# Perceiver network: context cross-attention, Mamba state-space scan, ternary feed-forward layers

A Trainium2 kernel in Tile, and a series of changes to it. Each change is traced through the code, then its result is given.

`x_all` runs the context cross-attention as units of batch, head and key split: `x_ks` forms keys, scores, running maxima and exponentials, `x_av` multiplies the exponentials by V tiles from `x_v`, and `x_wo` projects the normalised result. Most matrix products on this path split operands into float32r high and low parts and add three products in PSUM, while some V blocks use plain fp32. Weight preparation in `prep` and the later layers run as side generators advanced between attention steps, with split weights kept in DRAM scratch tiles. Tiles come from tagged pools with fixed slot counts, and tracked reads and writes of each tile order the DMA queues, TensorE, ScalarE, VectorE and GpSimd. For the last group the attention pools are closed and the remaining layers run from larger tail pools.

## The inputs

The reference program's inputs, by name, type and shape:

~~~text
x: float32 [8, 64, 512]
ctx_4096: float32 [8, 1601, 512]
L0_xattn_Wq: float32 [512, 4096]
L0_xattn_bq: float32 [4096]
L0_xattn_Wkv: float32 [512, 2048]
L0_xattn_bkv: float32 [2048]
L0_xattn_Wo: float32 [4096, 512]
L0_xattn_bo: float32 [512]
L0_attn_W_in: float32 [2048, 512]
L0_attn_conv_w: float32 [1024, 4]
L0_attn_conv_b: float32 [1024]
L0_attn_W_x: float32 [64, 1024]
L0_attn_W_dt: float32 [1024, 32]
L0_attn_b_dt: float32 [1024]
L0_attn_A_log: float32 [1024, 16]
L0_attn_D: float32 [1024]
L0_attn_W_out: float32 [512, 1024]
L0_ffn_weight: float32 [512, 512]
L0_ffn_bias: float32 [512]
L1_attn_wq: float32 [512, 512]
L1_attn_wk: float32 [512, 512]
L1_attn_wv: float32 [512, 512]
L1_attn_wo: float32 [512, 512]
L1_ffn_w_gate: float32 [8, 170, 64]
L1_ffn_w_up: float32 [8, 170, 64]
L1_ffn_w_down: float32 [8, 64, 170]
~~~

## The kernel

This version passes the check below. Parts that the changes do not touch are left out, as marked.

~~~python
from contextlib import ExitStack
import concourse.bass as bass
import concourse.tile as tile
from concourse import bass_isa, mybir
from concourse.masks import make_identity
from concourse._compat import with_exitstack
FP = mybir.dt.float32
FR = mybir.dt.float32r
AF = mybir.ActivationFunctionType
ALU = mybir.AluOpType
AX = mybir.AxisListType
PSUM = bass.MemoryType.PSUM
DRAM = bass.MemoryType.DRAM
P = 128
D = 512
NC = 4
T = 64
LK = 1601
LP = 1602
NKV = 8
G = 4
NT = 13
TAIL = LK - 12 * P
BLK = [(0, 256), (256, 256), (512, 256), (768, 256), (1024, 256), (1280, 322)]
SPLITS = [[0, 1, 2], [3, 4, 5]]
DIN = 1024
NCH = 8
NST = 16
HO = 1360
H8 = 170
NDN = 11
ISC = 128.0 ** -0.5
LAST_STAGE = 6
WOB = 4
KVB, OB = 4, 1
HILO = (0, 3)
VB, VRB, PHB = 4, 2, 1
BUFS = {"a2": 4, "lv": 3, "bc": 1, "xpad": 1, "b2": 6, "b4": 3, "w2": 4, "xr": 3}
BUFS_TAIL = {"a2": 6, "lv": 3, "du": 2, "bc": 2, "xpad": 4, "s4": 5, "da": 2, "kb": 2, "b2": 8, "b4": 3, "w2": 12, "xr": 3}
def tiles_of(split):
    out = []
    for k in SPLITS[split]:
        out += [2 * k, 2 * k + 1]
        if k == 5:
            out.append(12)
    return out
def rows_of(t):
    return TAIL if t == 12 else P
class Kernel:
    def __init__(self, ctx, tc, ins, out):
        self.ctx, self.tc, self.nc = ctx, tc, tc.nc
        self.i = ins
        self.out = out
        self.B = ins["x"].shape[0] // T
        self.n = 0
    def nm(self, s):
        self.n += 1
        return f"{s}_{self.n}"
    def sb(self, tag, shape, dt=FP, bufs=None, pool=None):
        if pool is None:
            pool, bufs = self.cp, bufs or self.bufs.get(tag)
        return pool.tile(shape, dt, name=self.nm(tag), tag=tag, bufs=bufs)
    def split(self, hi, lo, src, bias=None, eng=None):
        nc = self.nc
        eng = eng or nc.vector
        if bias is None:
            nc.scalar.copy(hi, src)
            eng.tensor_tensor(lo, src, hi.bitcast(FP), ALU.subtract)
        else:
            nc.scalar.activation(hi, src, AF.Identity, bias=bias)
            eng.scalar_tensor_tensor(lo, src, bias, hi.bitcast(FP), ALU.add, ALU.subtract)
    def rsqrt(self, out, v, eps, scale, pool, shape):
        nc = self.nc
        big = shape[1] > 1
# ... lines 75 to 86 left out
    def recip(self, out, w):
        nc = self.nc
        nc.scalar.activation(out, w, AF.Ln)
        nc.scalar.activation(out, out, AF.Exp, scale=-1.0)
        nc.vector.tensor_tensor(w, w, out, ALU.mult)
        nc.vector.scalar_tensor_tensor(out, w, 2.0, out, ALU.subtract, ALU.mult, reverse0=True)
    def layernorm(self, out, x, n, pool):
        nc = self.nc
        st = self.sb("ln_st", [P, 6], pool=pool)
        mv = self.sb("ln_mv", [P, 2], pool=pool)
        rs = self.sb("ln_rs", [P, 1], pool=pool)
        nc.vector.bn_stats(st[:n], x)
        nc.vector.bn_aggr(mv[:n], st[:n])
        self.rsqrt(rs[:n], mv[:n, 1:2], self.eps5, 1.0, pool, [n, 1])
        nc.vector.tensor_scalar(out, x, mv[:n, 0:1], rs[:n], ALU.subtract, ALU.mult)
    def consts(self):
        nc, i = self.nc, self.i
        c = self.ctx.enter_context(self.tc.tile_pool(name="const", bufs=1))
        self.c = c
        self.ident = c.tile([P, P], FP, name="ident")
        make_identity(nc, self.ident)
        self.eps5 = c.tile([P, 1], FP, name="eps5")
        nc.gpsimd.memset(self.eps5, 1e-5)
        self.eps6 = c.tile([P, 1], FP, name="eps6")
        nc.gpsimd.memset(self.eps6, 1e-6)
        def ld(name, shape):
            t = c.tile(shape, FP, name="c_" + name)
            nc.sync.dma_start(out=t, in_=i[name])
            return t
        self.bq = ld("bq", [P, 32])
        self.bk = ld("bk", [P, NKV])
        self.bv = ld("bv", [P, NKV])
    def consts2(self):
        nc, i = self.nc, self.i
        c = self.c
        def ld(name, shape):
            t = c.tile(shape, FP, name="c_" + name)
            nc.sync.dma_start(out=t, in_=i[name])
            return t
        self.cw = ld("conv_w", [P, NCH, 4])
        self.cb = ld("conv_b", [P, NCH])
        self.bdt = ld("b_dt", [P, NCH])
        self.A = ld("A_log", [P, NCH, NST])
        self.Dp = ld("Dp", [P, NCH])
        self.sgn_in = ld("sgn_in", [P, NC, 8])
        self.sgn_dn = ld("sgn_dn", [P, NDN, 8])
        self.rot = ld("rot", [P, 3])
        self.causal = ld("causal", [P, T])
        self.hmask = ld("hmask", [P, 8])
        self.rblk = ld("rblk", [64, 64])
        self.rmean = ld("rmean", [64, 1])
        nc.scalar.activation(self.A, self.A, AF.Exp)
        nc.vector.tensor_scalar(self.A, self.A, -1.0, None, ALU.mult)
    def scratch(self):
        d = self.ctx.enter_context(self.tc.tile_pool(name="scr", bufs=1, space=DRAM))
        self.d = d
        def t(name, shape):
            return d.tile(shape, FP, name="d_" + name)
        B = self.B
        self.wk_s = [t(f"wk{k}", [P, 2, NC, P]) for k in range(NKV)]
        self.wv_s = [t(f"wv{k}", [P, 2, NC, 256]) for k in range(NKV // 2)]
        self.q_s = [t(f"q{k}", [B, P, 2, G, T]) for k in range(NKV)]
        self.wout_s = [t(f"wout{h}", [P, 2, D]) for h in range(NCH)]
        self.wat_s = [[t(f"wat{m}_{c}", [P, 2, D]) for c in range(NC)] for m in range(4)]
        self.ffn_s = [t(f"ffn{c}", [P, D]) for c in range(NC)]
        self.gu_s = [[t(f"gu{m}_{c}", [P, HO]) for c in range(NC)] for m in range(2)]
        self.dn_s = [t(f"dn{c}", [P, D]) for c in range(NDN)]
        self.bc_s = [t(f"bc{g}", [32, P]) for g in range(B // 2)]
    def q_ln(self, p):
        nc, i = self.nc, self.i
        self.qp = p
        NQ = self.B * T
        self.qT = p.tile([P, 2, NC, NQ], FR, name="q_lnT", bufs=1)
# ... lines 160 to 170 left out
    def q_split(self, src, w):
        nc, p = self.nc, self.qp
        t = self.sb("q_w", [P, NC, w], pool=p, bufs=2)
        nc.sync.dma_start(out=t, in_=src)
        h = self.sb("q_wh", [P, 2, NC, w], FR, pool=p, bufs=2)
        self.split(h[:, 0], h[:, 1], t)
        return h
    def q_head(self, kv):
        nc, i, p = self.nc, self.i, self.qp
        NQ = self.B * T
        nc.sync.dma_start(out=self.wk_s[kv], in_=self.q_split(i["Wk"][kv], P).bitcast(FP))
        for gh in range(2):
            wh = self.q_split(i["Wq"][kv, :, :, gh * 256 : (gh + 1) * 256], 256)
            qt = [self.sb("q_t", [P, self.B, 2, T], FR, pool=p, bufs=3) for _ in range(2)]
            for g in range(2):
                ps = self.acc()
                k = 0
                for c in range(NC):
                    for a, b in ((0, 0), (0, 1), (1, 0)):
                        nc.tensor.matmul(
                            ps[:, :NQ], lhsT=wh[:, a, c, g * P : (g + 1) * P], rhs=self.qT[:, b, c, :], start=k == 0, stop=k == 11
                        )
                        k += 1
                psv = ps[:, :NQ].rearrange("p (b t) -> p b t", t=T)
                h = kv * G + gh * 2 + g
                self.split(qt[0][:, :, g, :], qt[1][:, :, g, :], psv, bias=self.bq[:, h : h + 1])
                yield 2.6
            for hl in range(2):
                nc.sync.dma_start(
                    out=self.q_s[kv][:, :, hl, 2 * gh : 2 * gh + 2].rearrange("b p g t -> p b (g t)"),
                    in_=qt[hl].rearrange("p b g t -> p b (g t)").bitcast(FP),
                )
        if kv % 2 == 0:
            nc.sync.dma_start(out=self.wv_s[kv // 2], in_=self.q_split(i["Wv"][kv // 2], 256).bitcast(FP))
    def x_ctx(self, b, k):
        nc = self.nc
        o, w = BLK[k]
        if k == 5:
            t = self.sb("cxt", [P, 2, NC, 322], FR, pool=self.xp, bufs=1)
        else:
            t = self.sb("cxb", [P, 2, NC, 256], FR, pool=self.xp, bufs=5)
        for c in range(NC):
            st = self.sb("cst", [P, 322], pool=self.xp, bufs=3)
            nc.sync.dma_start(out=st[:, :w], in_=self.i["ctxT"][b, c, :, o : o + w])
            self.split(t[:, 0, c, :], t[:, 1, c, :], st[:, :w], eng=nc.gpsimd)
        self.ctxb[(b, k)] = t
    def x_v(self, b, j, ts):
        nc = self.nc
        if j not in self.wv_t:
            w = self.sb("wv", [P, 2, NC, 256], FR, pool=self.xp, bufs=1)
            nc.sync.dma_start(out=w.bitcast(FP), in_=self.wv_s[j])
            self.wv_t = {j: w}
        w = self.wv_t[j]
        for tp in ts:
            ps = self.px.tile([P, 2, 256], FP, name=self.nm("v_ps"), tag="kv", bufs=KVB)
            exact = tp[0] // 2 in HILO
            if exact:
                vt = self.sb("vr", [P, 2, 2, 256], FR, pool=self.xp, bufs=VRB)
            else:
                vt = self.sb("v", [P, 2, 256], pool=self.xp, bufs=VB)
            for u, t in enumerate(tp):
                blk, o = (5, 256) if t == 12 else (t // 2, (t % 2) * P)
                r = rows_of(t)
                cx = self.ctxb[(b, blk)]
                k = 0
                for c in range(NC):
                    for a, m in ((0, 0), (0, 1), (1, 0)):
                        nc.tensor.matmul(ps[:r, u], lhsT=cx[:, a, c, o : o + r], rhs=w[:, m, c, :], start=k == 0, stop=k == 11)
                        k += 1
                self.v[(b, j, t)] = vt[:, :, u] if exact else vt[:, u]
                if u < len(tp) - 1:
                    yield 1.28
            if exact:
                self.split(vt[:, 0], vt[:, 1], ps)
            else:
                nc.scalar.copy(vt[:r, : len(tp)], ps[:r, : len(tp)])
            yield 1.28
    def x_ks(self, b, i, s):
        nc = self.nc
        if s == 0:
            w = self.sb("wk", [P, 2, NC, P], FR, pool=self.xp, bufs=2)
            nc.sync.dma_start(out=w.bitcast(FP), in_=self.wk_s[i])
            q = self.sb("q", [P, 2, 256], FR, pool=self.xp, bufs=2)
            nc.sync.dma_start(out=q.bitcast(FP), in_=self.q_s[i][b].rearrange("p l g t -> p l (g t)"))
            self.wq[(b, i)] = (w, q)
        w, q = self.wq[(b, i)]
        ts = tiles_of(s)
        S = self.sb("S", [P, 7, 256], pool=self.xp, bufs=2)
        def kblock(blk):
            wd = BLK[blk][1]
            cx = self.ctxb[(b, blk)]
            ps = self.px.tile([P, D], FP, name=self.nm("k_ps"), tag="kv", bufs=KVB)
            k = 0
            for c in range(NC):
                for a, m in ((0, 0), (0, 1), (1, 0)):
                    nc.tensor.matmul(ps[:, :wd], lhsT=w[:, a, c, :], rhs=cx[:, m, c, :], start=k == 0, stop=k == 11)
                    k += 1
            kt = self.sb("kt", [P, 2, 322], FR, pool=self.xp, bufs=3)
            self.split(kt[:, 0, :wd], kt[:, 1, :wd], ps[:, :wd], bias=self.bk[:, i : i + 1])
            return kt
        def sblock(blk, kt, n):
            for g in [(0, 1)] + ([(2,)] if blk == 5 else []):
                sp = self.px.tile([P, 2, 256], FP, name=self.nm("s_ps"), tag="kv", bufs=KVB)
                r = P
                for gi, u in enumerate(g):
                    r = rows_of(2 * blk + u)
                    for k, (a, m) in enumerate(((0, 0), (0, 1), (1, 0))):
                        nc.tensor.matmul(sp[:r, gi, :], lhsT=kt[:, a, u * P : u * P + r], rhs=q[:, m, :], start=k == 0, stop=k == 2)
                nc.scalar.copy(S[:r, n : n + len(g), :], sp[:r, : len(g), :])
                n += len(g)
        blks = SPLITS[s]
        kt = kblock(blks[0])
        for n, blk in enumerate(blks):
            yield 1.3
            kn = kblock(blks[n + 1]) if n + 1 < len(blks) else None
            sblock(blk, kt, 2 * n)
            kt = kn
            yield 0.65
        nf = len([t for t in ts if t != 12])
        mx = self.sb("mx", [P, 256], pool=self.xp, bufs=1)
        nc.vector.tensor_reduce(mx, S[:, :nf, :].rearrange("p n q -> p q n"), AX.X, ALU.max)
        if nf < len(ts):
            nc.vector.tensor_tensor(mx[:TAIL], mx[:TAIL], S[:TAIL, nf, :], ALU.max)
        if s > 0:
            nc.vector.tensor_tensor(mx, mx, self.M[(b, i, s - 1)], ALU.max)
        M = self.sb("M", [P, 256], pool=self.xp, bufs=4)
        nc.gpsimd.partition_all_reduce(M, mx, P, bass_isa.ReduceOp.max)
        self.M[(b, i, s)] = M
        if s > 0:
            e = self.M[(b, i, s - 1)]
            nc.vector.tensor_tensor(e, e, M, ALU.subtract)
            nc.scalar.activation(e, e, AF.Exp, scale=ISC)
            self.e[(b, i, s)] = e
        hl = {}
        for n0 in range(0, len(ts), 2):
            n1 = min(n0 + 2, len(ts))
            r = rows_of(ts[n1 - 1])
            m = n1 - n0
            sv = S[:r, n0:n1, :]
            nc.vector.tensor_tensor(sv, sv, M[:r, None, :].to_broadcast([r, m, 256]), ALU.subtract)
            nc.scalar.activation(sv, sv, AF.Exp, scale=ISC)
            if ts[n0] // 2 in HILO:
                hl[n0] = self.sb("ph", [P, 2, 2, 256], FR, pool=self.xp, bufs=PHB)
                self.split(hl[n0][:, 0], hl[n0][:, 1], sv, eng=nc.gpsimd)
        ss = self.sb("ss", [P, 256], pool=self.xp, bufs=3)
        nc.vector.tensor_reduce(ss, S[:, :nf, :].rearrange("p n q -> p q n"), AX.X, ALU.add)
        if nf < len(ts):
            nc.vector.tensor_tensor(ss[:TAIL], ss[:TAIL], S[:TAIL, nf, :], ALU.add)
        if s > 0:
            t = self.ss[(b, i, s - 1)]
            nc.gpsimd.tensor_tensor(t, t, self.e[(b, i, s)], ALU.mult)
            nc.gpsimd.tensor_tensor(ss, ss, t, ALU.add)
        self.ss[(b, i, s)] = ss
        self.pt[(b, i, s)] = (S, hl)
        yield 0.01
    def x_av(self, b, i, s):
        nc = self.nc
        ts = tiles_of(s)
        po = self.px.tile([P, 256], FP, name=self.nm("o_ps"), tag="o", bufs=OB)
        j, hc = i // 2, (i % 2) * P
        S, hl = self.pt[(b, i, s)]
        mm = []
        for n, t in enumerate(ts):
            r = rows_of(t)
            v = self.v[(b, j, t)]
            if n // 2 * 2 in hl:
                p = hl[n // 2 * 2]
                mm += [(1, v[:, a, hc : hc + P], p[:, m, n % 2]) for a, m in ((0, 0), (1, 0), (0, 1))]
            else:
                mm.append((0, v[:r, hc : hc + P], S[:r, n]))
        mm.sort(key=lambda m: m[0])
        for k, (_, v, x) in enumerate(mm):
            nc.tensor.matmul(po, lhsT=v, rhs=x, start=k == 0, stop=k == len(mm) - 1)
        yield 0.43 * len(ts)
        if s == 0:
            oa = self.sb("oA", [P, 256], pool=self.xp, bufs=2)
            nc.scalar.copy(oa, po)
            self.oa[(b, i)] = oa
        else:
            oa, e = self.oa[(b, i)], self.e[(b, i, s)]
            R, r = self.M[(b, i, s)], self.ss[(b, i, s)]
            nc.gpsimd.partition_all_reduce(R, self.ss[(b, i, s)], P, bass_isa.ReduceOp.add)
            nc.gpsimd.tensor_tensor(oa, oa, e, ALU.mult)
            nc.vector.tensor_tensor(oa, po, oa, ALU.add)
            self.recip(r, R)
            nc.vector.tensor_tensor(oa, oa, r, ALU.mult)
            ot = self.sb("ot", [P, 256], pool=self.xp, bufs=2)
            nc.scalar.activation(ot, oa, AF.Identity, bias=self.bv[:, i : i + 1])
            self.ot[(b, i)] = ot
            yield 0.01
    def x_wo(self, b, j):
        nc = self.nc
        q0, n = self.place[b]
        if j == 0 and q0 == 0:
            x = self.xw.tile([P, D], FP, name=self.nm("x1"), tag="x1")
            self.x1[b] = x
            nc.sync.dma_start(out=x[:n], in_=self.i["x"][b * T : b * T + n, :])
            bo = self.sb("wo", [P, D], pool=self.xp, bufs=WOB)
            nc.sync.dma_start(out=bo, in_=self.i["bo"])
            nc.gpsimd.tensor_tensor(x[:n], x[:n], bo[:n], ALU.add)
        x = self.x1[b - q0 // T][q0 : q0 + T]
        ps = self.acc()
        for h in range(2 * G):
            w = self.sb("wo", [P, D], pool=self.xp, bufs=WOB)
            nc.sync.dma_start(out=w, in_=self.i["Wo"][2 * j * G + h])
            ot = self.ot[(b, 2 * j + h // G)]
            r0 = (h % 2) * T
            nc.tensor.matmul(ps[r0 : r0 + T], lhsT=ot[:, (h % G) * T : (h % G + 1) * T], rhs=w, start=h < 2, stop=h >= 2 * G - 2)
            if h % 2:
                yield 0.85
        t = self.sb("wo", [P, D], pool=self.xp, bufs=WOB)[q0 : q0 + T]
        o0 = T - q0
        nc.scalar.copy(t, ps[o0 : o0 + T])
        nc.vector.tensor_tensor(x, ps[q0 : q0 + T], x, ALU.add)
        nc.vector.tensor_tensor(x, x, t, ALU.add)
        yield 0.01
    def x_all(self, batches):
# ... lines 388 to 394 left out
        def need(b, s):
            for k in SPLITS[s]:
                if (b, k) not in self.ctxb:
                    self.x_ctx(b, k)
        def ks(u):
            need(u[0], u[2])
            for c in self.x_ks(*u):
                yield c, None
        def v(pr, ts):
            need(pr[0], 1 if ts[0][0] >= 6 else 0)
            for c in self.x_v(pr[0], pr[1], ts):
                yield c, None
        def q(kv):
            if kv < NKV:
                for _ in self.q_head(kv):
                    yield 0, None
# ... lines 411 to 414 left out
        wo = None
        for n, u in enumerate(units):
            if n + 1 < len(units):
                yield from ks(units[n + 1])
            if wo:
# ... lines 420 to 424 left out
            for c in self.x_av(*u):
                yield c, None
            pr, ts = vwork[n]
            if pr is not None:
                yield from v(pr, ts)
            if n < 16 and n % 2 == 1:
                yield from q(n // 2 + 2)
# ... lines 432 to 436 left out
    def prep(self):
        nc, i = self.nc, self.i
        self.consts2()
        def hilo(src, dst):
            w = self.sb("b2", [P, D])
            nc.sync.dma_start(out=w, in_=src)
            t = self.sb("b4", [P, 2, D], FR)
            self.split(t[:, 0], t[:, 1], w, eng=nc.gpsimd)
            nc.sync.dma_start(out=dst, in_=t.bitcast(FP))
        for h in range(NCH):
            hilo(i["W_outT"][h], self.wout_s[h])
            yield 1.5
        acc = self.sb("pf_acc", [P, 2, NC])
        fw = []
        for c in range(NC):
            w = self.sb("b2", [P, D])
            nc.sync.dma_start(out=w, in_=i["ffnT"][c])
            pos = self.sb("b2", [P, D])
            nc.vector.tensor_scalar(pos, w, 0.5, None, ALU.is_gt)
            nt = self.sb("b2", [P, D])
            nc.vector.scalar_tensor_tensor(nt, w, -0.5, pos, ALU.is_lt, ALU.subtract)
            t = self.sb("b4", [P, 2, D], FR)
            nc.scalar.activation(t[:, 0], nt, AF.Copy, scale=-1.0)
            nc.sync.dma_start(out=self.ffn_s[c], in_=t[:, 0].bitcast(FP))
            m = self.sb("b2", [P, D])
            nc.vector.tensor_tensor(m, t[:, 0].bitcast(FP), w, ALU.mult)
            nc.vector.tensor_reduce(acc[:, 0, c : c + 1], m, AX.X, ALU.add)
            nc.vector.tensor_reduce(acc[:, 1, c : c + 1], nt, AX.X, ALU.add, apply_absolute_value=True)
            yield 3
        tot = self.sb("pf_tot", [P, 2])
        nc.vector.tensor_reduce(tot, acc, AX.X, ALU.add)
        al = self.sb("pf_all", [P, 2])
        nc.gpsimd.partition_all_reduce(al, tot, P, bass_isa.ReduceOp.add)
        self.s_ffn = self.c.tile([P, 1], FP, name="s_ffn")
        d = self.sb("pf_d", [P, 2])
# ... lines 472 to 482 left out
        sums = self.sb("po_s", [P, 4])
        for m, name in enumerate(("w_gate", "w_up", "w_down")):
            for hf in range(2):
                w = self.sb("b2", [P, D])
                nc.sync.dma_start(out=w[:, :340], in_=i[name][:, hf * 340 : (hf + 1) * 340])
                r = self.sb("po_r", [P, 2])
                nc.vector.tensor_reduce(r[:, hf : hf + 1], w[:, :340], AX.X, ALU.add, apply_absolute_value=True)
                if hf == 0:
                    nc.vector.tensor_copy(sums[:, m : m + 1], r[:, 0:1])
                else:
                    nc.vector.tensor_tensor(sums[:, m : m + 1], sums[:, m : m + 1], r[:, 1:2], ALU.add)
        self.oct = self.c.tile([P, 3], FP, name="s_oct")
        self.othr = self.c.tile([P, 2, 3], FP, name="s_othr")
        nc.gpsimd.partition_all_reduce(self.oct, sums[:, :3], P, bass_isa.ReduceOp.add)
        nc.vector.tensor_scalar(self.oct, self.oct, 1.0 / (8 * H8 * 64), None, ALU.mult)
        nc.vector.tensor_scalar(self.othr[:, 0], self.oct, 0.5, None, ALU.mult)
        nc.vector.tensor_scalar(self.othr[:, 1], self.oct, -0.5, None, ALU.mult)
        yield 1
        def tern(m, src, sgn, dst, w, ko):
            wt = self.sb("b2", [P, D])
            nc.sync.dma_start(out=wt[:, :w], in_=src)
            pos = self.sb("b2", [P, D])
            nc.vector.tensor_scalar(pos[:, :w], wt[:, :w], self.othr[:, 0, m : m + 1], None, ALU.is_gt)
            nc.vector.scalar_tensor_tensor(pos[:, :w], wt[:, :w], self.othr[:, 1, m : m + 1], pos[:, :w], ALU.is_lt, ALU.subtract)
            t = self.sb("b2", [P, D], FR)
            o = ko[1]
            nk = w // o
            nc.gpsimd.tensor_tensor(
                t[:, :w].rearrange("p (k o) -> p k o", o=o),
                pos[:, :w].rearrange("p (k o) -> p k o", o=o),
                sgn[:, :, None].to_broadcast([P, nk, o]),
                ALU.mult,
            )
            nc.sync.dma_start(out=dst, in_=t[:, :w].bitcast(FP))
        for m, name in enumerate(("gateM", "upM")):
            for c in range(NC):
                for k in range(0, 8, 2):
# ... lines 520 to 522 left out
        for c in range(NDN):
            tern(2, i["downM"][c], self.sgn_dn[:, c, :], self.dn_s[c], D, (8, 64))
            yield 2
    def lnT(self, x, n, hl=True, tg="b2"):
        ln = self.sb(tg, [P, D])
        self.layernorm(ln, x, P, self.cp)
        return self.trT(ln, n, hl, tg)
    def trT(self, ln, n, hl=True, tg="b2"):
        nc = self.nc
        tp = self.acc().rearrange("p (c t) -> p c t", t=P)
        for c in range(NC):
            nc.tensor.transpose(tp[:, c, :], ln[:, c * P : (c + 1) * P], self.ident)
        if hl:
            r = self.sb("b4", [P, 2, NC, P], FR)
            self.split(r[:, 0], r[:, 1], tp)
            return lambda c, a: r[:, a, c, :]
        r = self.sb(tg, [P, NC, P], FP)
        nc.scalar.copy(r, tp)
        return lambda c, a: r[:, c, :]
    def acc(self):
        return self.pc.tile([P, D], FP, name=self.nm("acc"), tag="acc", bufs=self.accb)
    def silu(self, x, e, r):
        nc = self.nc
        nc.scalar.activation(e, x, AF.Exp, scale=-1.0)
        nc.vector.tensor_scalar(e, e, 1.0, 1e38, ALU.add, ALU.min)
        self.recip(r, e)
        nc.vector.tensor_tensor(x, x, r, ALU.mult)
    def lin(self, lt, wts, N=D, exact=False, tg="w2"):
        ps = self.acc()[:, :N]
        for c, w in enumerate(wts):
            self.mm3(ps, lambda a: lt(c, a), w, N, c == 0, c == len(wts) - 1, exact, tg)
        return ps
    def mm3(self, ps, lhsT, wt, N, start, stop, exact=False, tg="w2"):
        nc = self.nc
        if exact:
# ... lines 558 to 576 left out
        def ffn(x, xo):
            ps = self.lin(self.lnT(x, n), self.ffn_s, exact=True)
            yield 6
            fb = self.sb("b2", [P, D])
            nc.sync.dma_start(out=fb, in_=i["ffn_b"])
            nc.gpsimd.tensor_tensor(fb, fb, x, ALU.add)
            nc.vector.scalar_tensor_tensor(xo, ps, self.s_ffn, fb, ALU.mult, ALU.add)
            yield 3
# ... lines 585 to 596 left out
    def mamba(self, gi, x, xo):
# ... lines 598 to 601 left out
        def proj(m):
            w = self.sb(self.tw, [P, NC, P])
            nc.sync.dma_start(out=w, in_=i["W_inT"][m])
            ps = self.acc()
            for k in range(NC):
                nc.tensor.matmul(ps[:, :P], lhsT=w[:, k, :], rhs=lt(k, 0), start=k == 0, stop=k == NC - 1)
            return ps[:, :P].rearrange("p (b t) -> p b t", t=T)
        def gate(c, z):
            nc.scalar.copy(z[:, c % 4], proj(NCH + c))
            if c % 4 == 3:
                self.silu(z, self.sb("a2", [P, 4, 2, T]), self.sb("a2", [P, 4, 2, T]))
# ... lines 613 to 660 left out
        HS = self.hs
        nh = NST // HS
        dus = None if tail else self.sb("lv", [P, NCH, 2, T])
        def bcast(sh):
            bc = self.sb("bc", [P, 2, HS, 2, T])
            for a in range(2):
                r = a * NST + sh * HS
                nc.sync.dma_start(
                    out=bc[:, a].rearrange("p s b t -> p (s b t)"),
                    in_=self.bc_s[gi][r : r + HS].rearrange("r t -> (r t)")[None, :].to_broadcast([P, HS * P]),
                )
            return bc
        def scan(c, sh, bc):
            da = self.sb(self.td, [P, HS, 2, T])
            for s in range(HS):
                k = sh * HS + s
                nc.scalar.activation(da[:, s], dt[:, c], AF.Exp, scale=self.A[:, c, k : k + 1])
            nc.gpsimd.memset(da[:, :, :, 0:1], 0.0)
            du = self.sb("du", [P, 2, T]) if tail else dus[:, c]
            if tail or sh == 0:
                nc.gpsimd.tensor_tensor(du, dt[:, c], u[:, c], ALU.mult)
            h = self.sb(self.ts, [P, HS, 2, T])
            nc.gpsimd.tensor_tensor(h, bc[:, 0], du[:, None].to_broadcast([P, HS, 2, T]), ALU.mult)
            hf, df = h.rearrange("p s b t -> p (s b t)"), da.rearrange("p s b t -> p (s b t)")
            nc.vector.tensor_tensor_scan(hf, df, hf, 0.0, ALU.mult, ALU.add)
            (nc.gpsimd if c % 2 and not tail else nc.vector).tensor_tensor(h, h, bc[:, 1], ALU.mult)
            return h, da[:, 0]
        wps = None
        if tail:
            bcs = [bcast(sh) for sh in range(nh)]
            wps = self.acc()
            yps = {}
            def finish(c):
                uc = u[:, c]
                nc.vector.scalar_tensor_tensor(uc, uc, self.Dp[:, c : c + 1], yps[c][:, :P].rearrange("p (b t) -> p b t", t=T), ALU.mult, ALU.add)
                nc.vector.tensor_tensor(uc, uc, z[:, c], ALU.mult)
                self.mamba_out(c, uc, wps)
            for c in range(NCH):
                yps[c] = self.acc()
                for sh in range(nh):
                    h, _ = scan(c, sh, bcs[sh])
                    for s in range(HS):
                        k = sh * HS + s
                        nc.tensor.matmul(yps[c][:, :P], lhsT=self.ident, rhs=h[:, s].rearrange("p b t -> p (b t)"), start=k == 0, stop=k == NST - 1)
                if c:
                    finish(c - 1)
                yield 15
            finish(NCH - 1)
        else:
            for sh in range(nh):
                bc = bcast(sh)
                for c in range(NCH):
                    h, y = scan(c, sh, bc)
                    nc.vector.tensor_reduce(y.rearrange("p b t -> p (b t)"), h.rearrange("p s b t -> p (b t) s"), AX.X, ALU.add)
                    nc.vector.scalar_tensor_tensor(u[:, c], u[:, c], self.Dp[:, c : c + 1] if sh == 0 else 1.0, y, ALU.mult, ALU.add)
                    yield 16.0 / nh
            wps = self.acc()
            for c in range(NCH):
                if c % 4 == 0:
                    z = self.sb("a2", [P, 4, 2, T])
                gate(c, z)
                yield 0.8
                if c % 4 == 3:
                    uc = u[:, c - 3 : c + 1]
                    nc.vector.tensor_tensor(uc, uc, z, ALU.mult)
                    for k in range(c - 3, c + 1):
                        self.mamba_out(k, u[:, k], wps)
                        yield 1
        nc.vector.tensor_tensor(xo, wps, x, ALU.add)
    def mamba_out(self, c, uc, ps):
        yt = self.sb("a2", [P, 2, P], FR)
        self.split(yt[:, 0, :], yt[:, 1, :], uc.rearrange("p b t -> p (b t)"))
        self.mm3(ps, lambda a: yt[:, a, :], self.wout_s[c], D, c == 0, c == NCH - 1, tg=self.t4)
    def softplus(self, x, shape):
        nc = self.nc
        z = self.sb("a2", shape)
        w = self.sb("a2", shape)
        l = self.sb("a2", shape)
        q = self.sb("a2", shape) if self.tail else w
        nc.scalar.activation(z, x, AF.Abs)
        nc.scalar.activation(z, z, AF.Exp, scale=-1.0)
        nc.vector.tensor_scalar(w, z, 1.0, None, ALU.add)
        nc.scalar.activation(l, w, AF.Ln)
        nc.vector.scalar_tensor_tensor(w, w, -1.0, z, ALU.add, ALU.subtract)
        nc.vector.tensor_tensor(l, l, w, ALU.subtract)
        nc.gpsimd.tensor_scalar(q, z, 1.0 / 3.0, -0.5, ALU.mult, ALU.add)
        nc.gpsimd.tensor_tensor(q, q, z, ALU.mult)
        nc.gpsimd.tensor_scalar(q, q, 1.0, None, ALU.add)
        nc.gpsimd.tensor_tensor(q, q, z, ALU.mult)
        nc.vector.tensor_tensor(q, q, l, ALU.subtract)
        nc.vector.scalar_tensor_tensor(q, z, 2e-3, q, ALU.is_lt, ALU.mult)
        nc.vector.tensor_tensor(l, l, q, ALU.add)
        nc.vector.scalar_tensor_tensor(x, x, 0.0, l, ALU.max, ALU.add)
    def xattn1(self, bs, x, xo):
        nc, i = self.nc, self.i
        lt = self.lnT(x, P, hl=False)
        GW = [(0, 256), (0, 256), (1, 256), (1, 256), (2, 192), (2, 192), (2, 194)]
        SW = [512, 512, 577]
        TS = ((0, 4), (4, 8), (8, NT))
        def scores(k, b):
            q0 = k * T
            if self.tail:
                s = self.sb("bc", [T, LP])
                S = [s[:, :512], s[:, 512:1024], s[:, 1024:]]
            else:
                S = [self.sb("b2", [T, 512]), self.sb("b2", [T, 512]), self.sb("b2", [T, 578])]
            o = 0
            for m, w in GW:
                ps = self.acc()
                cx = self.sb(self.tc4, [P, NC, 256])
                nc.sync.dma_start(out=cx[:, :, :w], in_=i["ctxT"][b, :, :, o : o + w].rearrange("c p k -> p c k"))
                for c in range(2):
                    for half in range(2):
                        nc.tensor.matmul(
                            ps[half * T : half * T + T, :w], lhsT=lt(2 * half + c, 0)[:, q0 : q0 + T], rhs=cx[:, 2 * half + c, :w], start=c == 0, stop=c == 1
                        )
# ... lines 777 to 925 left out
        def lins(o, w):
            gu = []
            for m in range(2):
                ps = self.lin(lt, [g[:, o : o + w] for g in self.gu_s[m]], N=w, exact=True)
                t = self.sb("b2", [P, D])
                nc.scalar.activation(t[:, :w], ps, AF.Copy, scale=self.oct[:, m : m + 1])
                gu.append(t)
                yield 2
            gus[o] = gu
# ... lines 935 to 960 left out
    def setup(self, **env):
        self.__dict__.update(env)
    def run(self):
# ... lines 964 to 966 left out
        self.pc = ctx.enter_context(tc.tile_pool(name="pc", bufs=2, space=PSUM))
        xctx = ctx.enter_context(ExitStack())
        self.px = xctx.enter_context(tc.tile_pool(name="px", bufs=2, space=PSUM))
        self.consts()
        self.scratch()
        self.xw = ctx.enter_context(tc.tile_pool(name="xw", bufs=2))
        self.xp = xctx.enter_context(tc.tile_pool(name="xp", bufs=2))
        qctx = ctx.enter_context(ExitStack())
        self.q_ln(qctx.enter_context(tc.tile_pool(name="qp", bufs=2, side="right")))
        B = self.B
# ... lines 977 to 983 left out
        def start(gen, now, cost, end):
            env = {k: getattr(self, k) for k in ENV}
            side.append({"gen": gen, "cost": cost, "got": 0.0, "t0": now, "end": end, "env": env})
# ... lines 987 to 1003 left out
        for cost, fin in self.x_all(list(range(B))):
            xdone += cost
            advance(xdone / X_COST)
            if fin == 0:
                qctx.close()
                self.cp = ctx.enter_context(tc.tile_pool(name="cp", bufs=2, side="right"))
                start(self.prep(), xdone / X_COST, PREP_COST, PREP_END)
            if fin is not None and gi < len(groups) and groups[gi][-1] == fin:
                g = groups[gi]
                now = xdone / X_COST
                last = gi == len(groups) - 1
                if last:
                    xctx.close()
                    self.pc = ctx.enter_context(tc.tile_pool(name="pt", bufs=3, space=PSUM))
                    self.cp = ctx.enter_context(tc.tile_pool(name="tp", bufs=2))
                    self.setup(bufs=BUFS_TAIL, accb=5, hs=8, tail=True, ahead=2, **TAGS_TAIL)
                start(self.chain(gi, g), now, CHAIN_COST, now + SPAN[gi])
                if last:
                    side.insert(0, side.pop())
# ... lines 1023 to 1026 left out
TAGS = {"tw": "a2", "ts": "a2", "td": "a2", "tc4": "b4", "tk": "b2", "t4": "w2", "tl": "b2", "tn": "w2"}
TAGS_TAIL = {"tw": "w2", "ts": "s4", "td": "da", "tc4": "s4", "tk": "kb", "t4": "s4", "tl": "lv", "tn": "a2"}
ENV = ("cp", "pc", "bufs", "accb", "hs", "tail", "ahead", *TAGS)
GROUPS = {8: [2, 2, 2, 2], 2: [2]}
SPAN = [3.0, 3.0, 3.0, 0.2]
PREP_END = 2.2
X_COST = 236.0
PREP_COST = 120.0
PRINT_COST = False
CHAIN_COST = 377.0
@with_exitstack
def perceiver_kernel(ctx: ExitStack, tc: tile.TileContext, ins, out: bass.AP):
    Kernel(ctx, tc, ins, out).run()
def _oct():
    import numpy as np
    triples = [(1, 2, 3), (1, 4, 5), (1, 7, 6), (2, 4, 6), (2, 5, 7), (3, 4, 7), (3, 6, 5)]
    J = np.zeros((8, 8), np.int64)
    S = np.zeros((8, 8), np.float32)
    def put(j, i, k, s):
        J[i, k], S[i, k] = j, s
# ... lines 1047 to 1051 left out
    for a, b, c in triples:
        for x, y, z in ((a, b, c), (b, c, a), (c, a, b)):
            put(x, y, z, 1.0)
            put(y, x, z, -1.0)
    return J, S
def _layout(inp):
    import numpy as np
    f = np.float32
    B = inp["x"].shape[0]
# ... lines 1061 to 1089 left out
    J, S = _oct()
# ... lines 1091 to 1104 left out
    t = np.tile(np.arange(T, dtype=f), 2)
    r["rot"] = np.stack([np.cos(t), -np.sin(t), np.sin(t)], axis=1).astype(f)
    q = np.tile(np.arange(T), 2)[:, None]
# ... lines 1108 to 1113 left out
def kernel(**inputs):
# ... lines 1115 to 1121 left out
    for name, a in _layout({k: _np.asarray(v) for k, v in inputs.items()}).items():
        arrays[f"in_{name}_dram"] = a
        ins[name] = nc.dram_tensor(f"in_{name}_dram", a.shape, _mybir.dt.from_np(a.dtype), kind="ExternalInput").ap()
    B = inputs["x"].shape[0]
    out = nc.dram_tensor("out_0_dram", (B * T, D), _mybir.dt.from_np(_np.dtype("float32")), kind="ExternalOutput").ap()
# ... lines 1127 to 1131 left out
~~~

## The check

Each version is built for the chip and then run in the instruction-level simulator with its race detector on. The run must end, and the outputs must be finite and agree with the reference within bounds. A version can fail by a data race (a PSUM bank conflict among them), a semaphore race, a deadlock, NaN or inf, wrong values, a read of memory that it has not written, or a refusal by the build. The simulator fills memory that was never written with NaN and refuses most reads of bytes that still belong to an earlier tile. Tile gives a tile its slot at its first write; tiles of one tag take their slots in the order in which the code first writes them, while other ready work may be reordered; a deadlock over slots is found when the kernel is built.

## Change 1, to the kernel above

This one passes the check and is taken as given; some later changes start from it.

~~~diff
--- before.py
+++ after.py
@@ -1032,7 +1032,7 @@
 PREP_END = 2.2
 X_COST = 236.0
 PREP_COST = 120.0
-PRINT_COST = False
+PRINT_COST = True
 CHAIN_COST = 377.0
 @with_exitstack
 def perceiver_kernel(ctx: ExitStack, tc: tile.TileContext, ins, out: bass.AP):
~~~

## Change 2, to the kernel above

~~~diff
--- before.py
+++ after.py
@@ -33,8 +33,6 @@
 LAST_STAGE = 6
 WOB = 4
 KVB, OB = 4, 1
-HILO = (0, 3)
-VB, VRB, PHB = 4, 2, 1
 BUFS = {"a2": 4, "lv": 3, "bc": 1, "xpad": 1, "b2": 6, "b4": 3, "w2": 4, "xr": 3}
 BUFS_TAIL = {"a2": 6, "lv": 3, "du": 2, "bc": 2, "xpad": 4, "s4": 5, "da": 2, "kb": 2, "b2": 8, "b4": 3, "w2": 12, "xr": 3}
 def tiles_of(split):
@@ -126,7 +124,7 @@
         self.cw = ld("conv_w", [P, NCH, 4])
         self.cb = ld("conv_b", [P, NCH])
         self.bdt = ld("b_dt", [P, NCH])
-        self.A = ld("A_log", [P, NCH, NST])
+        alog = ld("A_log", [P, NCH, NST])
         self.Dp = ld("Dp", [P, NCH])
         self.sgn_in = ld("sgn_in", [P, NC, 8])
         self.sgn_dn = ld("sgn_dn", [P, NDN, 8])
@@ -135,7 +133,8 @@
         self.hmask = ld("hmask", [P, 8])
         self.rblk = ld("rblk", [64, 64])
         self.rmean = ld("rmean", [64, 1])
-        nc.scalar.activation(self.A, self.A, AF.Exp)
+        self.A = c.tile([P, NCH, NST], FP, name="c_A")
+        nc.scalar.activation(self.A, alog, AF.Exp)
         nc.vector.tensor_scalar(self.A, self.A, -1.0, None, ALU.mult)
     def scratch(self):
         d = self.ctx.enter_context(self.tc.tile_pool(name="scr", bufs=1, space=DRAM))
@@ -209,8 +208,10 @@
             t = self.sb("cxt", [P, 2, NC, 322], FR, pool=self.xp, bufs=1)
         else:
             t = self.sb("cxb", [P, 2, NC, 256], FR, pool=self.xp, bufs=5)
+            if k == 0:
+                nc.gpsimd.memset(t.bitcast(FP), 0.0)
         for c in range(NC):
-            st = self.sb("cst", [P, 322], pool=self.xp, bufs=3)
+            st = self.sb("cst", [P, 322], pool=self.xp, bufs=2)
             nc.sync.dma_start(out=st[:, :w], in_=self.i["ctxT"][b, c, :, o : o + w])
             self.split(t[:, 0, c, :], t[:, 1, c, :], st[:, :w], eng=nc.gpsimd)
         self.ctxb[(b, k)] = t
@@ -223,11 +224,7 @@
         w = self.wv_t[j]
         for tp in ts:
             ps = self.px.tile([P, 2, 256], FP, name=self.nm("v_ps"), tag="kv", bufs=KVB)
-            exact = tp[0] // 2 in HILO
-            if exact:
-                vt = self.sb("vr", [P, 2, 2, 256], FR, pool=self.xp, bufs=VRB)
-            else:
-                vt = self.sb("v", [P, 2, 256], pool=self.xp, bufs=VB)
+            vt = self.sb("v", [P, 2, 256], pool=self.xp, bufs=7)
             for u, t in enumerate(tp):
                 blk, o = (5, 256) if t == 12 else (t // 2, (t % 2) * P)
                 r = rows_of(t)
@@ -237,13 +234,10 @@
                     for a, m in ((0, 0), (0, 1), (1, 0)):
                         nc.tensor.matmul(ps[:r, u], lhsT=cx[:, a, c, o : o + r], rhs=w[:, m, c, :], start=k == 0, stop=k == 11)
                         k += 1
-                self.v[(b, j, t)] = vt[:, :, u] if exact else vt[:, u]
+                self.v[(b, j, t)] = vt[:, u]
                 if u < len(tp) - 1:
                     yield 1.28
-            if exact:
-                self.split(vt[:, 0], vt[:, 1], ps)
-            else:
-                nc.scalar.copy(vt[:r, : len(tp)], ps[:r, : len(tp)])
+            nc.scalar.copy(vt[:r, : len(tp)], ps[:r, : len(tp)])
             yield 1.28
     def x_ks(self, b, i, s):
         nc = self.nc
@@ -301,7 +295,6 @@
             nc.vector.tensor_tensor(e, e, M, ALU.subtract)
             nc.scalar.activation(e, e, AF.Exp, scale=ISC)
             self.e[(b, i, s)] = e
-        hl = {}
         for n0 in range(0, len(ts), 2):
             n1 = min(n0 + 2, len(ts))
             r = rows_of(ts[n1 - 1])
@@ -309,9 +302,7 @@
             sv = S[:r, n0:n1, :]
             nc.vector.tensor_tensor(sv, sv, M[:r, None, :].to_broadcast([r, m, 256]), ALU.subtract)
             nc.scalar.activation(sv, sv, AF.Exp, scale=ISC)
-            if ts[n0] // 2 in HILO:
-                hl[n0] = self.sb("ph", [P, 2, 2, 256], FR, pool=self.xp, bufs=PHB)
-                self.split(hl[n0][:, 0], hl[n0][:, 1], sv, eng=nc.gpsimd)
+        self.pt[(b, i, s)] = S
         ss = self.sb("ss", [P, 256], pool=self.xp, bufs=3)
         nc.vector.tensor_reduce(ss, S[:, :nf, :].rearrange("p n q -> p q n"), AX.X, ALU.add)
         if nf < len(ts):
@@ -321,26 +312,16 @@
             nc.gpsimd.tensor_tensor(t, t, self.e[(b, i, s)], ALU.mult)
             nc.gpsimd.tensor_tensor(ss, ss, t, ALU.add)
         self.ss[(b, i, s)] = ss
-        self.pt[(b, i, s)] = (S, hl)
         yield 0.01
     def x_av(self, b, i, s):
         nc = self.nc
         ts = tiles_of(s)
         po = self.px.tile([P, 256], FP, name=self.nm("o_ps"), tag="o", bufs=OB)
         j, hc = i // 2, (i % 2) * P
-        S, hl = self.pt[(b, i, s)]
-        mm = []
+        S = self.pt[(b, i, s)]
         for n, t in enumerate(ts):
             r = rows_of(t)
-            v = self.v[(b, j, t)]
-            if n // 2 * 2 in hl:
-                p = hl[n // 2 * 2]
-                mm += [(1, v[:, a, hc : hc + P], p[:, m, n % 2]) for a, m in ((0, 0), (1, 0), (0, 1))]
-            else:
-                mm.append((0, v[:r, hc : hc + P], S[:r, n]))
-        mm.sort(key=lambda m: m[0])
-        for k, (_, v, x) in enumerate(mm):
-            nc.tensor.matmul(po, lhsT=v, rhs=x, start=k == 0, stop=k == len(mm) - 1)
+            nc.tensor.matmul(po, lhsT=self.v[(b, j, t)][:r, hc : hc + P], rhs=S[:r, n], start=n == 0, stop=n == len(ts) - 1)
         yield 0.43 * len(ts)
         if s == 0:
             oa = self.sb("oA", [P, 256], pool=self.xp, bufs=2)
@@ -684,7 +665,7 @@
             hf, df = h.rearrange("p s b t -> p (s b t)"), da.rearrange("p s b t -> p (s b t)")
             nc.vector.tensor_tensor_scan(hf, df, hf, 0.0, ALU.mult, ALU.add)
             (nc.gpsimd if c % 2 and not tail else nc.vector).tensor_tensor(h, h, bc[:, 1], ALU.mult)
-            return h, da[:, 0]
+            return h
         wps = None
         if tail:
             bcs = [bcast(sh) for sh in range(nh)]
@@ -698,7 +679,7 @@
             for c in range(NCH):
                 yps[c] = self.acc()
                 for sh in range(nh):
-                    h, _ = scan(c, sh, bcs[sh])
+                    h = scan(c, sh, bcs[sh])
                     for s in range(HS):
                         k = sh * HS + s
                         nc.tensor.matmul(yps[c][:, :P], lhsT=self.ident, rhs=h[:, s].rearrange("p b t -> p (b t)"), start=k == 0, stop=k == NST - 1)
@@ -710,7 +691,8 @@
             for sh in range(nh):
                 bc = bcast(sh)
                 for c in range(NCH):
-                    h, y = scan(c, sh, bc)
+                    h = scan(c, sh, bc)
+                    y = self.sb("y", [P, 2, T], bufs=1)
                     nc.vector.tensor_reduce(y.rearrange("p b t -> p (b t)"), h.rearrange("p s b t -> p (b t) s"), AX.X, ALU.add)
                     nc.vector.scalar_tensor_tensor(u[:, c], u[:, c], self.Dp[:, c : c + 1] if sh == 0 else 1.0, y, ALU.mult, ALU.add)
                     yield 16.0 / nh
~~~

The change drops the high/low path for V and the probabilities, gives `v` seven slots and `cst` two, adds separate tiles for `self.A` and `y`, and zeroes block 0's `cxb`. Two things are to be checked: whether seven `v` slots cover every tile `x_av` must still read when `x_v` writes another, and whether the `memset` of `cxb` lands before the `split` writes to that tile.

One `(b, j)` has thirteen key tiles, and a `vt` of `[P, 2, 256]` takes the two of one block, with tile 12 alone, so `x_v` makes seven tiles. Their readers are the `x_av` calls of heads `2j` and `2j + 1`; the diff moves no call. The kernel above carries the same sequence on four `v` and two `vr` slots, six tiles held at most. Seven slots hold every such set, and a whole `(b, j)`.

`nc.gpsimd.memset(t.bitcast(FP), 0.0)` is the first write of block 0's tile and takes the slot. The four `split` calls then write `t[:, 0, c, :]` on ScalarE and `t[:, 1, c, :]` on GpSimd: 2 × 4 × 256 columns, the whole tile. Each is a tracked write after the `memset`, so no zero reaches a matmul.

Space also holds while the attention pools are open. Per partition, `v`, `vr` and `ph` took 8192 + 8192 + 4096 bytes; seven `v` slots take 14336, and `cst` gives back 1312. `c_A` and `y` add 512 each, in `const` and `cp`.

Verdict: it passes the check.

Result: the version passed the check.

## Change 3, on top of change 1

~~~diff
--- before.py
+++ after.py
@@ -34,7 +34,7 @@
 WOB = 4
 KVB, OB = 4, 1
 HILO = (0, 3)
-VB, VRB, PHB = 4, 2, 1
+VB, VRB, PHB = 5, 2, 1
 BUFS = {"a2": 4, "lv": 3, "bc": 1, "xpad": 1, "b2": 6, "b4": 3, "w2": 4, "xr": 3}
 BUFS_TAIL = {"a2": 6, "lv": 3, "du": 2, "bc": 2, "xpad": 4, "s4": 5, "da": 2, "kb": 2, "b2": 8, "b4": 3, "w2": 12, "xr": 3}
 def tiles_of(split):
@@ -126,7 +126,7 @@
         self.cw = ld("conv_w", [P, NCH, 4])
         self.cb = ld("conv_b", [P, NCH])
         self.bdt = ld("b_dt", [P, NCH])
-        self.A = ld("A_log", [P, NCH, NST])
+        alog = ld("A_log", [P, NCH, NST])
         self.Dp = ld("Dp", [P, NCH])
         self.sgn_in = ld("sgn_in", [P, NC, 8])
         self.sgn_dn = ld("sgn_dn", [P, NDN, 8])
@@ -135,7 +135,8 @@
         self.hmask = ld("hmask", [P, 8])
         self.rblk = ld("rblk", [64, 64])
         self.rmean = ld("rmean", [64, 1])
-        nc.scalar.activation(self.A, self.A, AF.Exp)
+        self.A = c.tile([P, NCH, NST], FP, name="c_A")
+        nc.scalar.activation(self.A, alog, AF.Exp)
         nc.vector.tensor_scalar(self.A, self.A, -1.0, None, ALU.mult)
     def scratch(self):
         d = self.ctx.enter_context(self.tc.tile_pool(name="scr", bufs=1, space=DRAM))
@@ -210,7 +211,7 @@
         else:
             t = self.sb("cxb", [P, 2, NC, 256], FR, pool=self.xp, bufs=5)
         for c in range(NC):
-            st = self.sb("cst", [P, 322], pool=self.xp, bufs=3)
+            st = self.sb("cst", [P, 322], pool=self.xp, bufs=2)
             nc.sync.dma_start(out=st[:, :w], in_=self.i["ctxT"][b, c, :, o : o + w])
             self.split(t[:, 0, c, :], t[:, 1, c, :], st[:, :w], eng=nc.gpsimd)
         self.ctxb[(b, k)] = t
@@ -255,7 +256,8 @@
             self.wq[(b, i)] = (w, q)
         w, q = self.wq[(b, i)]
         ts = tiles_of(s)
-        S = self.sb("S", [P, 7, 256], pool=self.xp, bufs=2)
+        Sr = self.sb("S", [P, 7, 256], FR, pool=self.xp, bufs=2)
+        S = Sr.bitcast(FP)
         def kblock(blk):
             wd = BLK[blk][1]
             cx = self.ctxb[(b, blk)]
@@ -301,7 +303,7 @@
             nc.vector.tensor_tensor(e, e, M, ALU.subtract)
             nc.scalar.activation(e, e, AF.Exp, scale=ISC)
             self.e[(b, i, s)] = e
-        hl = {}
+        hi = {}
         for n0 in range(0, len(ts), 2):
             n1 = min(n0 + 2, len(ts))
             r = rows_of(ts[n1 - 1])
@@ -310,9 +312,9 @@
             nc.vector.tensor_tensor(sv, sv, M[:r, None, :].to_broadcast([r, m, 256]), ALU.subtract)
             nc.scalar.activation(sv, sv, AF.Exp, scale=ISC)
             if ts[n0] // 2 in HILO:
-                hl[n0] = self.sb("ph", [P, 2, 2, 256], FR, pool=self.xp, bufs=PHB)
-                self.split(hl[n0][:, 0], hl[n0][:, 1], sv, eng=nc.gpsimd)
-        ss = self.sb("ss", [P, 256], pool=self.xp, bufs=3)
+                hi[n0] = self.sb("ph", [P, 2, 256], FR, pool=self.xp, bufs=PHB)
+                nc.scalar.copy(hi[n0], sv)
+        ss = self.sb("ss", [P, 256], pool=self.xp, bufs=2)
         nc.vector.tensor_reduce(ss, S[:, :nf, :].rearrange("p n q -> p q n"), AX.X, ALU.add)
         if nf < len(ts):
             nc.vector.tensor_tensor(ss[:TAIL], ss[:TAIL], S[:TAIL, nf, :], ALU.add)
@@ -321,21 +323,24 @@
             nc.gpsimd.tensor_tensor(t, t, self.e[(b, i, s)], ALU.mult)
             nc.gpsimd.tensor_tensor(ss, ss, t, ALU.add)
         self.ss[(b, i, s)] = ss
-        self.pt[(b, i, s)] = (S, hl)
+        for n0, h in hi.items():
+            nc.gpsimd.tensor_tensor(Sr[:, n0 : n0 + 2], S[:, n0 : n0 + 2], h.bitcast(FP), ALU.subtract)
+        self.pt[(b, i, s)] = (S, Sr, hi)
         yield 0.01
     def x_av(self, b, i, s):
         nc = self.nc
         ts = tiles_of(s)
         po = self.px.tile([P, 256], FP, name=self.nm("o_ps"), tag="o", bufs=OB)
         j, hc = i // 2, (i % 2) * P
-        S, hl = self.pt[(b, i, s)]
+        S, Sr, hi = self.pt[(b, i, s)]
         mm = []
         for n, t in enumerate(ts):
             r = rows_of(t)
             v = self.v[(b, j, t)]
-            if n // 2 * 2 in hl:
-                p = hl[n // 2 * 2]
-                mm += [(1, v[:, a, hc : hc + P], p[:, m, n % 2]) for a, m in ((0, 0), (1, 0), (0, 1))]
+            if n // 2 * 2 in hi:
+                h = hi[n // 2 * 2][:, n % 2]
+                lo = Sr[:, n]
+                mm += [(1, v[:, a, hc : hc + P], x) for a, x in ((0, h), (1, h), (0, lo))]
             else:
                 mm.append((0, v[:r, hc : hc + P], S[:r, n]))
         mm.sort(key=lambda m: m[0])
@@ -684,7 +689,7 @@
             hf, df = h.rearrange("p s b t -> p (s b t)"), da.rearrange("p s b t -> p (s b t)")
             nc.vector.tensor_tensor_scan(hf, df, hf, 0.0, ALU.mult, ALU.add)
             (nc.gpsimd if c % 2 and not tail else nc.vector).tensor_tensor(h, h, bc[:, 1], ALU.mult)
-            return h, da[:, 0]
+            return h
         wps = None
         if tail:
             bcs = [bcast(sh) for sh in range(nh)]
@@ -698,7 +703,7 @@
             for c in range(NCH):
                 yps[c] = self.acc()
                 for sh in range(nh):
-                    h, _ = scan(c, sh, bcs[sh])
+                    h = scan(c, sh, bcs[sh])
                     for s in range(HS):
                         k = sh * HS + s
                         nc.tensor.matmul(yps[c][:, :P], lhsT=self.ident, rhs=h[:, s].rearrange("p b t -> p (b t)"), start=k == 0, stop=k == NST - 1)
@@ -710,7 +715,8 @@
             for sh in range(nh):
                 bc = bcast(sh)
                 for c in range(NCH):
-                    h, y = scan(c, sh, bc)
+                    h = scan(c, sh, bc)
+                    y = self.sb("y", [P, 2, T], bufs=1)
                     nc.vector.tensor_reduce(y.rearrange("p b t -> p (b t)"), h.rearrange("p s b t -> p (b t) s"), AX.X, ALU.add)
                     nc.vector.scalar_tensor_tensor(u[:, c], u[:, c], self.Dp[:, c : c + 1] if sh == 0 else 1.0, y, ALU.mult, ALU.add)
                     yield 16.0 / nh
~~~

The change keeps only the high part in `ph`, writes the low part over `S` through `Sr`, resizes `v`, `cst` and `ss`, and gives `self.A` and `y` their own tiles. Two things are to be checked: whether the low parts reach `Sr` only after the reductions into `ss` have read `S`, and whether two `ss` slots cover all sums live at once across `x_ks` and `x_av`.

`nc.scalar.copy(hi[n0], sv)` and the reductions into `ss` read `S`. The `nc.gpsimd.tensor_tensor(Sr[:, n0 : n0 + 2], ...)` lines come after them and write bytes of the same tile, so each write is held until those reads finish. That place holds.

For the sums, the unit order matters. The version it starts from makes five `v` tiles per `(b, j)` (blocks 1, 2, 4, 5 and tile 12) on four slots. Both heads of a pair read all five, and the single `o` slot keeps `x_av` calls in order, so both heads must do split 0 before either does split 1.

After `(b, 0, 0)` and `(b, 1, 0)`, both `ss` slots are held. With head 0 going first (the other order is symmetric), unit `(b, 0, 1)` starts its sum with `nc.vector.tensor_reduce(ss, ...)`, which needs a third. Head 0's old sum is freed only by `nc.gpsimd.tensor_tensor(ss, ss, t, ALU.add)`, which reads that unwritten `ss`. Head 1's is freed by the same line in `(b, 1, 1)`, whose `ss` comes later in the tag. Neither slot returns: a deadlock.

Verdict: it deadlocks.

Result: the version deadlocked.

~~~text
DeadlockException: Deadlock detected!
Tile wo_254_1630 (needed by I-1631, InstDMACopy from kernel.py::380) is waiting for a slot of tag 'wo' of pool 'xp' (bufs=4); all of that tag's slots are held by wo_250_1618, wo_251_1621, wo_252_1624, wo_253_1627.
Tile x1_2531_15079 (needed by I-15080, InstDMACopy from kernel.py::372) is waiting for a slot of tag 'x1' of pool 'xw' (bufs=2); all of that tag's slots are held by x1_1389_8327, x1_247_1612.
Tile cst_556_3688 (needed by I-3689, InstDMACopy from kernel.py::215) is waiting for a slot of tag 'cst' of pool 'xp' (bufs=2); all of that tag's slots are held by cst_554_3680, cst_555_3684.
[cut]
~~~

## Change 4, on top of change 1

~~~diff
--- before.py
+++ after.py
@@ -34,7 +34,7 @@
 WOB = 4
 KVB, OB = 4, 1
 HILO = (0, 3)
-VB, VRB, PHB = 4, 2, 1
+VB, VRB, PHB = 5, 2, 1
 BUFS = {"a2": 4, "lv": 3, "bc": 1, "xpad": 1, "b2": 6, "b4": 3, "w2": 4, "xr": 3}
 BUFS_TAIL = {"a2": 6, "lv": 3, "du": 2, "bc": 2, "xpad": 4, "s4": 5, "da": 2, "kb": 2, "b2": 8, "b4": 3, "w2": 12, "xr": 3}
 def tiles_of(split):
@@ -126,7 +126,7 @@
         self.cw = ld("conv_w", [P, NCH, 4])
         self.cb = ld("conv_b", [P, NCH])
         self.bdt = ld("b_dt", [P, NCH])
-        self.A = ld("A_log", [P, NCH, NST])
+        alog = ld("A_log", [P, NCH, NST])
         self.Dp = ld("Dp", [P, NCH])
         self.sgn_in = ld("sgn_in", [P, NC, 8])
         self.sgn_dn = ld("sgn_dn", [P, NDN, 8])
@@ -135,7 +135,8 @@
         self.hmask = ld("hmask", [P, 8])
         self.rblk = ld("rblk", [64, 64])
         self.rmean = ld("rmean", [64, 1])
-        nc.scalar.activation(self.A, self.A, AF.Exp)
+        self.A = c.tile([P, NCH, NST], FP, name="c_A")
+        nc.scalar.activation(self.A, alog, AF.Exp)
         nc.vector.tensor_scalar(self.A, self.A, -1.0, None, ALU.mult)
     def scratch(self):
         d = self.ctx.enter_context(self.tc.tile_pool(name="scr", bufs=1, space=DRAM))
@@ -210,7 +211,7 @@
         else:
             t = self.sb("cxb", [P, 2, NC, 256], FR, pool=self.xp, bufs=5)
         for c in range(NC):
-            st = self.sb("cst", [P, 322], pool=self.xp, bufs=3)
+            st = self.sb("cst", [P, 322], pool=self.xp, bufs=2)
             nc.sync.dma_start(out=st[:, :w], in_=self.i["ctxT"][b, c, :, o : o + w])
             self.split(t[:, 0, c, :], t[:, 1, c, :], st[:, :w], eng=nc.gpsimd)
         self.ctxb[(b, k)] = t
@@ -255,7 +256,8 @@
             self.wq[(b, i)] = (w, q)
         w, q = self.wq[(b, i)]
         ts = tiles_of(s)
-        S = self.sb("S", [P, 7, 256], pool=self.xp, bufs=2)
+        Sr = self.sb("S", [P, 7, 256], FR, pool=self.xp, bufs=2)
+        S = Sr.bitcast(FP)
         def kblock(blk):
             wd = BLK[blk][1]
             cx = self.ctxb[(b, blk)]
@@ -301,7 +303,7 @@
             nc.vector.tensor_tensor(e, e, M, ALU.subtract)
             nc.scalar.activation(e, e, AF.Exp, scale=ISC)
             self.e[(b, i, s)] = e
-        hl = {}
+        hi = {}
         for n0 in range(0, len(ts), 2):
             n1 = min(n0 + 2, len(ts))
             r = rows_of(ts[n1 - 1])
@@ -310,9 +312,9 @@
             nc.vector.tensor_tensor(sv, sv, M[:r, None, :].to_broadcast([r, m, 256]), ALU.subtract)
             nc.scalar.activation(sv, sv, AF.Exp, scale=ISC)
             if ts[n0] // 2 in HILO:
-                hl[n0] = self.sb("ph", [P, 2, 2, 256], FR, pool=self.xp, bufs=PHB)
-                self.split(hl[n0][:, 0], hl[n0][:, 1], sv, eng=nc.gpsimd)
-        ss = self.sb("ss", [P, 256], pool=self.xp, bufs=3)
+                hi[n0] = self.sb("ph", [P, 2, 256], FR, pool=self.xp, bufs=PHB)
+                nc.scalar.copy(hi[n0], sv)
+        ss = self.sb("ss", [P, 256], pool=self.xp, bufs=2)
         nc.vector.tensor_reduce(ss, S[:, :nf, :].rearrange("p n q -> p q n"), AX.X, ALU.add)
         if nf < len(ts):
             nc.vector.tensor_tensor(ss[:TAIL], ss[:TAIL], S[:TAIL, nf, :], ALU.add)
@@ -321,21 +323,24 @@
             nc.gpsimd.tensor_tensor(t, t, self.e[(b, i, s)], ALU.mult)
             nc.gpsimd.tensor_tensor(ss, ss, t, ALU.add)
         self.ss[(b, i, s)] = ss
-        self.pt[(b, i, s)] = (S, hl)
+        for n0, h in hi.items():
+            nc.gpsimd.tensor_tensor(Sr[:, n0 : n0 + 2], S[:, n0 : n0 + 2], h.bitcast(FP), ALU.subtract)
+        self.pt[(b, i, s)] = (S, Sr, hi)
         yield 0.01
     def x_av(self, b, i, s):
         nc = self.nc
         ts = tiles_of(s)
         po = self.px.tile([P, 256], FP, name=self.nm("o_ps"), tag="o", bufs=OB)
         j, hc = i // 2, (i % 2) * P
-        S, hl = self.pt[(b, i, s)]
+        S, Sr, hi = self.pt[(b, i, s)]
         mm = []
         for n, t in enumerate(ts):
             r = rows_of(t)
             v = self.v[(b, j, t)]
-            if n // 2 * 2 in hl:
-                p = hl[n // 2 * 2]
-                mm += [(1, v[:, a, hc : hc + P], p[:, m, n % 2]) for a, m in ((0, 0), (1, 0), (0, 1))]
+            if n // 2 * 2 in hi:
+                h = hi[n // 2 * 2][:, n % 2]
+                lo = Sr[:, n]
+                mm += [(1, v[:, a, hc : hc + P], x) for a, x in ((0, h), (1, h), (0, lo))]
             else:
                 mm.append((0, v[:r, hc : hc + P], S[:r, n]))
         mm.sort(key=lambda m: m[0])
~~~

The change keeps only the high part in `ph`, writes the low part over `S` through `Sr`, resizes `v`, `cst` and `ss`, and loads `A_log` into its own tile. Two things are to be checked: whether two `ss` slots suffice for the sums that `x_ks` and `x_av` hold in `units` order, and whether `ph`'s single slot is released by `x_av` without waiting on the next `x_ks`.

In `x_ks`, split 1 writes a fresh `ss` by `nc.vector.tensor_reduce`, and the last read of split 0's sum, `t`, is the add into that `ss`. Between them the other head's sum may be live. It is: the version it starts from has four `v` slots for five `v` tiles per `(b, j)`, both heads read all five, and `OB` = 1 keeps `x_av` in order. That fits only if both heads finish split 0 before split 1.

So, with head 0 going first (the other order is symmetric), `(b, 0, 0)` and `(b, 1, 0)` hold both `ss` slots when `(b, 0, 1)` needs one for its reduction. The first is released by `nc.gpsimd.tensor_tensor(ss, ss, t, ALU.add)`, which needs that reduction's output; the second by the add of `(b, 1, 1)`, whose `ss` is behind it in the tag. Three are needed, two exist, and the circle closes.

`ph` is read by its own unit's `x_av`, which takes nothing from the next `x_ks`. But that `x_av` also reads `Sr[:, n]`, written after the stalled reduction, so the `ph` of `(b, 0, 1)` stays held as a consequence. The build finds a deadlock.

Verdict: it deadlocks.

Result: the version deadlocked.

~~~text
DeadlockException: Deadlock detected!
Tile wo_254_1630 (needed by I-1631, InstDMACopy from kernel.py::380) is waiting for a slot of tag 'wo' of pool 'xp' (bufs=4); all of that tag's slots are held by wo_250_1618, wo_251_1621, wo_252_1624, wo_253_1627.
Tile x1_2499_15047 (needed by I-15048, InstDMACopy from kernel.py::372) is waiting for a slot of tag 'x1' of pool 'xw' (bufs=2); all of that tag's slots are held by x1_1389_8327, x1_247_1612.
Tile cst_556_3688 (needed by I-3689, InstDMACopy from kernel.py::215) is waiting for a slot of tag 'cst' of pool 'xp' (bufs=2); all of that tag's slots are held by cst_554_3680, cst_555_3684.
[cut]
~~~
